# A change to a kernel

A Trainium2 kernel in raw Bass. Each change is traced through the code before it is run; then its result is given, and at the end why.

## The inputs

From the reference program:

~~~python
kernel_name = 'mk_cond_resid_d4_seqx_r2_3bbf1d'
~~~

The reference program's inputs, by name, type and shape:

~~~text
x: float32 [128, 128, 2048]
cond_128: float32 [128, 128]
fside_S_0: float32 [128]
L0_cond_weight: float32 [128, 32, 9]
L0_cond_c_weight: float32 [128, 128]
L1_cond_W0: float32 [128, 128]
L1_cond_b0: float32 [128]
L1_cond_W1: float32 [128, 128]
L1_cond_b1: float32 [128]
L1_cond_W2: float32 [128, 8]
L1_cond_b2: float32 [8]
L1_cond_weight: float32 [8, 128, 128, 1]
L1_cond_bias_k: float32 [8, 128]
L2_cond_weight: float32 [128, 32, 9]
L2_cond_c_weight: float32 [128, 128]
L3_cond_W0: float32 [128, 128]
L3_cond_b0: float32 [128]
L3_cond_W1: float32 [128, 128]
L3_cond_b1: float32 [128]
L3_cond_W2: float32 [128, 8]
L3_cond_b2: float32 [8]
L3_cond_weight: float32 [8, 128, 128, 1]
L3_cond_bias_k: float32 [8, 128]
~~~

## The kernel

This version passes the check below. Lines that stand in the diff are not repeated here, as marked.

~~~python
from contextlib import ExitStack
# ... lines 2 to 7 stand in the diff
P = 128
GROUPS = 4
CG = P // GROUPS
PH = 4
HALVES = 2
BANK = 512
PB = 2
CONV_BIAS, MIX1_BIAS, MIX3_BIAS, BIASES = (0, 1), 2, 6, 7
KIND_ORDER = (1, 2, 0, 3)
def conditioned_layers(nc, x, emb_t, eye, fside, conv_w, ctx_w, mlp, out):
    B, C, L = x.shape
    S = L // PH
    R = S // 2
    TAPS = conv_w[0].shape[0]
# ... lines 22 to 34 stand in the diff
        xph = [sb(f"xph{v}", [P, GROUPS, PB, S + 2]) for v in range(2)]
# ... lines 36 to 76 stand in the diff
        max_ready = sem("max_ready")
        mlp_dve = sem("mlp_dve")
        bias_pe = sem("bias_pe")
        bias_ready = sem("bias_ready")
        agg_pe = sem("agg_pe")
        agg_act = sem("agg_act")
        agg_dve = sem("agg_dve")
# ... lines 84 to 91 stand in the diff
        half_ready = sem("half_ready")
        mid_ready = sem("mid_ready")
        y_ready = sem("y_ready")
        mix1_loaded = sem("mix1_loaded")
        mix3_loaded = sem("mix3_loaded")
        mix1_done = sem("mix1_done")
        xph1_ready = sem("xph1_ready")
        mix3_done = sem("mix3_done")
        out_ready = sem("out_ready")
        out_stored = [sem(f"out_stored{b}") for b in range(PB)]
        def stage0(i, j):
            return j if isinstance(i, int) and i == 0 else 8 * i - 4 + j
        def stage2(n, j):
            return 8 * n + 8 + j - (4 if isinstance(n, int) and n == PAIRS - 1 else 0)
        def pipeline(eng, step):
            step(0)
            step(1)
            with eng.Fori(2, PAIRS - 2) as i:
                step(i)
            step(PAIRS - 2)
            step(PAIRS - 1)
            step(PAIRS)
        def is_front(i):
            return not (isinstance(i, int) and i >= PAIRS)
        def is_back(i):
            return not (isinstance(i, int) and i < 1)
# ... lines 118 to 146 stand in the diff
                        sp.wait_ge(mix1_done, PB * GROUPS * n)
                    else:
                        sp.wait_ge(mix3_done, PB * n)
# ... lines 150 to 166 stand in the diff
                if has(i, 1):
                    load_mix(0, i + 1)
                if is_back(i):
                    for b in range(PB):
                        sp.wait_ge(out_ready, PB * (i - 1) + b + 1)
# ... lines 172 to 220 stand in the diff
            pe.wait_ge(filled, 1)
            for m in range(2):
                pe.matmul(psum[:, m, 0, 0:B], par[m]["w0"], emb_sb, start=True, stop=True).then_inc(mlp_pe, 1)
            for m in range(2):
                pe.wait_ge(mlp_act, 1 + m)
                pe.matmul(psum[:, m, 1, 0:B], par[m]["w1"], hid[m]["h"], start=True, stop=True).then_inc(mlp_pe, 1)
            for m in range(2):
                pe.wait_ge(mlp_act, 3 + m)
                pe.matmul(psum[:, m, 2, 0:EXPERTS], hid[m]["h1"], par[m]["w2"], start=True, stop=False)
                pe.matmul(psum[:, m, 2, 0:EXPERTS], ones[0:1, 0:B], par[m]["b2"][0:1, :], start=False,
                          stop=True).then_inc(mlp_pe, 1)
# ... lines 232 to 240 stand in the diff
                for g in range(GROUPS):
                    mm = pe.matmul(psum[CG * j:CG * (j + 1), 1, 2, B * g:B * (g + 1)],
                                   par[0]["bias_k"][0:EXPERTS, CG * g:CG * (g + 1)],
# ... lines 244 to 272 stand in the diff
            def mix1(i, b):
                for g in range(GROUPS):
                    for j in range(PH):
                        mm = pe.matmul(psum[CG * j:CG * (j + 1), b, g, :], mixw[0][:, b, CG * g:CG * (g + 1)],
                                       y[0][:, j, b, :], start=True, stop=True)
                    mm.then_inc(mix1_done, 1)
            def mix3(n, b):
                for j in range(PH):
                    mm = pe.matmul(psum[:, b, j, :], mixw[1][:, b, :], y[1][:, j, b, :], start=True, stop=True)
                mm.then_inc(mix3_done, 1)
            def step(i):
                first = isinstance(i, int) and i == 0
                second = isinstance(i, int) and i == 1
                def conv_free(stage):
# ... lines 287 to 292 stand in the diff
                if is_front(i):
                    for j in range(PH):
                        def free(pos, j=j):
# ... lines 296 to 304 stand in the diff
                        conv(0, j, free)
                if is_back(i):
                    for j in range(PH):
                        def free(pos, j=j):
                            if j == 0:
                                pe.wait_ge(dif2_ready, 4 * (i - 1) + pos + 1)
                            if j >= 2:
                                conv_free(stage2(i - 1, j))(pos)
                            elif is_front(i):
                                conv_free(stage2(i - 1, j))(pos)
                            elif pos == 0:
                                pe.wait_ge(out_ready, PB * (i - 2) + j + 1)
                        conv(1, j, free)
                if is_front(i):
                    pe.wait_ge(y_ready, stage0(i, PH - 1) + 1)
                    pe.wait_ge(mix1_loaded, 16 * PB * (i + 1))
                    for b in range(PB):
# ... lines 322 to 327 stand in the diff
                    for b in range(PB):
                        if is_front(i):
                            pe.wait_ge(xph1_ready, PB * GROUPS * i + GROUPS * (b + 1))
                        mix3(i - 1, b)
# ... lines 332 to 337 stand in the diff
                    act.wait_ge(mlp_pe, 2 * layer + m + 1)
                    nc.scalar.activation(hid[m][hout], psum[:, m, layer, 0:B], ACT.Gelu,
                                         bias=par[m][bias]).then_inc(mlp_act, 1)
            for m in range(2):
# ... lines 342 to 377 stand in the diff
                if not (isinstance(i, int) and i <= 1):
                    act.wait_ge(out_ready, PB * (i - 1))
                act.wait_ge(bias_ready, 4)
                for back in range(2):
                    if is_back(i) if back else is_front(i):
                        nc.scalar.copy(bias_now[:, back], bias_table[:, bass.ds(PB * (i - back), PB), :]
                                       ).then_inc(bias_picked, 1)
                act.wait_ge(bias_picked, 1 if isinstance(i, int) and i == 0 else
                            2 * i + (0 if isinstance(i, int) and i == PAIRS else 1))
            def step(i):
# ... lines 388 to 399 stand in the diff
                    for b in range(PB):
                        for g in range(GROUPS):
                            act.wait_ge(mix1_done, PB * GROUPS * i + GROUPS * b + g + 1)
# ... lines 403 to 408 stand in the diff
                        if not (isinstance(i, int) and i == 1):
                            act.wait_ge(out_stored[b], 16 * (i - 1))
                        nc.scalar.activation(outb[:, b, :].rearrange("p (s j) -> p j s", j=PH), psum[:, b, :, :],
                                             ACT.Identity, bias=bias_now[:, 1, b, MIX3_BIAS:MIX3_BIAS + 1]
                                             ).then_inc(out_ready, 1)
            pipeline(act, step)
        @block.vector
        def _(dve):
# ... lines 417 to 449 stand in the diff
                                        ALU.add).then_inc(bias_ready, 1)
            dve.wait_ge(bias_pe, 3)
            nc.vector.tensor_copy(bias_table[:, :, MIX3_BIAS], psum[:, 0, 2, 0:B]).then_inc(bias_ready, 1)
            dve.wait_ge(bias_pe, 4)
# ... lines 454 to 486 stand in the diff
                in0, in1, op = {0: (d[0], d[2], ALU.subtract), 1: (d[1], d[2], ALU.add),
                                2: (d[2], d[1], ALU.subtract), 3: (d[1], d[3], ALU.subtract)}[kind]
                nc.vector.tensor_tensor(dif[v][:, kind].rearrange("p g b r -> p (g b) r"), in0, in1,
# ... lines 490 to 540 stand in the diff
           L3_cond_b0, L3_cond_W1, L3_cond_b1, L3_cond_W2, L3_cond_b2, L3_cond_weight, L3_cond_bias_k):
    import numpy as np
    import concourse.bacc as bacc
    from concourse.bass_utils import run_bass_kernel_spmd
    nc = bacc.Bacc("TRN2", target_bir_lowering=False, num_devices=1)
    arrays = {}
    def give(name, a):
        a = np.ascontiguousarray(a)
        arrays[name] = a
        return nc.dram_tensor(name, a.shape, mybir.dt.from_np(a.dtype), kind="ExternalInput").ap()
    def taps(w):
        w = np.asarray(w)
        o, c, k = w.shape
        return w.reshape(o // c, c, c, k).transpose(3, 2, 0, 1)
    def experts(w):
        w = np.asarray(w)
        return w[..., 0].transpose(0, 2, 1).reshape(w.shape[0], -1)
    def col(a):
        return np.asarray(a).reshape(-1, 1)
    def row(a):
        return np.asarray(a).reshape(1, -1)
    x = np.asarray(x)
    args = {
        "x": give("x", x),
        "emb_t": give("emb_t", np.asarray(cond_128).T),
        "eye": give("eye", np.eye(x.shape[1], dtype=np.float32)),
        "fside": give("fside", col(fside_S_0)),
        "conv_w": [give("conv_w0", taps(L0_cond_weight)), give("conv_w2", taps(L2_cond_weight))],
        "ctx_w": [give("ctx_w0", np.asarray(L0_cond_c_weight).T), give("ctx_w2", np.asarray(L2_cond_c_weight).T)],
        "mlp": [
            {"w0": give("w0_1", L1_cond_W0), "b0": give("b0_1", col(L1_cond_b0)), "w1": give("w1_1", L1_cond_W1),
             "b1": give("b1_1", col(L1_cond_b1)), "w2": give("w2_1", L1_cond_W2), "b2": give("b2_1", row(L1_cond_b2)),
             "experts": give("experts_1", experts(L1_cond_weight)), "bias_k": give("bias_k_1", L1_cond_bias_k)},
            {"w0": give("w0_3", L3_cond_W0), "b0": give("b0_3", col(L3_cond_b0)), "w1": give("w1_3", L3_cond_W1),
             "b1": give("b1_3", col(L3_cond_b1)), "w2": give("w2_3", L3_cond_W2), "b2": give("b2_3", row(L3_cond_b2)),
             "experts": give("experts_3", experts(L3_cond_weight)), "bias_k": give("bias_k_3", L3_cond_bias_k)},
        ],
        "out": nc.dram_tensor("out", x.shape, F32, kind="ExternalOutput").ap(),
    }
    conditioned_layers(nc, **args)
    r = run_bass_kernel_spmd(nc, [arrays], core_ids=[0])
    return r.results[0]["out"]
~~~

## The check

Each version is built for the chip and then run in the instruction-level simulator with its race detector on. The run must end, and the outputs must be finite and agree with the reference within bounds. A version can fail by a data race, a semaphore race, a deadlock, NaN or inf, wrong values, a read of memory that it has not written, or a refusal by the build. The simulator fills memory that was never written with NaN and refuses most reads of bytes that still belong to an earlier tile.

## Change 1, to the kernel above

~~~diff
--- before.py
+++ after.py
@@ -2,6 +2,7 @@
 import concourse.bass as bass
 from concourse import mybir
 F32 = mybir.dt.float32
+BF16 = mybir.dt.bfloat16
 ALU = mybir.AluOpType
 ACT = mybir.ActivationFunctionType
 AX = mybir.AxisListType
@@ -22,13 +23,17 @@
     HALO = TAPS // 2
     PAIRS = B // PB
     EXPERTS = mlp[0]["w2"].shape[1]
+    PARTS = 3
+    ROWS = PARTS * PARTS * EXPERTS + 1
+    SPLIT = EXPERTS * P * P // P
     CHUNK = 4 * BANK
-    CHUNKS = 2 * P * P // CHUNK
+    CHUNKS = P * P // CHUNK
     assert C == P and B == P and S == BANK and PB * R == BANK and TAPS == 2 * PH + 1 and PAIRS > 4
     mix_dram = [nc.dram_tensor(f"mix_dram{m}", (B, P * P), F32).ap() for m in range(2)]
+    parts_dram = [nc.dram_tensor(f"parts_dram{m}", (PARTS * EXPERTS + 1, P * P), BF16).ap() for m in range(2)]
     with ExitStack() as ctx:
-        def sb(name, shape):
-            return ctx.enter_context(nc.sbuf_tensor(name, shape, F32))
+        def sb(name, shape, dtype=F32):
+            return ctx.enter_context(nc.sbuf_tensor(name, shape, dtype))
         def sem(name):
             return ctx.enter_context(nc.semaphore(name))
         xin = sb("xin", [P, PB, L])
@@ -36,41 +41,50 @@
         dif = [sb(f"dif{v}", [P, 4, GROUPS, PB, R]) for v in range(2)]
         y = [sb(f"y{v}", [P, PH, PB, S]) for v in range(2)]
         outb = sb("outb", [P, PB, L])
-        half = sb("half", [P, 2, 2, BANK])
+        half = sb("half", [P, 2, BANK])
         mid = sb("mid", [P, 2, 2, BANK])
-        wino = [sb(f"wino{v}", [P, 4, GROUPS, PH, CG]) for v in range(2)]
+        wino = [sb(f"wino{v}", [P, 4, PH, GROUPS, CG]) for v in range(2)]
         mixw = [sb(f"mixw{m}", [P, PB, P]) for m in range(2)]
         bias_table = sb("bias_table", [P, B, BIASES])
         bias_now = sb("bias_now", [P, 2, PB, BIASES])
         psum = ctx.enter_context(nc.psum_tensor("psum", [P, HALVES, 4, BANK], F32))
         blocks = [y[v][:].rearrange("p j b s -> p (j b s)")[:, 0:3 * BANK].rearrange(
-            "p (m g j o) -> p m g j o", m=3, g=GROUPS, j=PH) for v in range(2)]
+            "p (m j g o) -> p m j g o", m=3, g=GROUPS, j=PH) for v in range(2)]
         room = [y[v][:].rearrange("p j b s -> p (j b s)")[:, 3 * BANK:] for v in range(2)]
-        experts = [dif[v][:].rearrange("p k g b r -> p (k g b r)") for v in range(2)]
-        EXP_COLS = experts[0].shape[1]
-        stage_out = outb[:]
+        flat = xph[1][:].rearrange("p g b s -> p (g b s)")
+        part = [[flat[:, (2 * q + m) * SPLIT // 2:(2 * q + m + 1) * SPLIT // 2].bitcast(BF16) for m in range(2)]
+                for q in range(PARTS)]
+        rest = [mid[:, m, :, :].rearrange("p a n -> p (a n)") for m in range(2)]
+        rows = dif[1][:].rearrange("p k g b r -> p (k g b r)").bitcast(BF16)[0:ROWS, :]
         used = [0, 0]
         def carve(v, cols):
             used[v] += cols
             return room[v][:, used[v] - cols:used[v]]
         emb_sb = carve(0, B)
-        eye_sb = carve(0, P)
+        eye_sb = carve(1, P)
         ones = carve(0, P)
         fside_sb = carve(0, 1)
         ctx_sb = [carve(0, P) for _ in range(2)]
+        eye16 = carve(1, P // 2).bitcast(BF16)
         par, hid = [], []
         for m in range(2):
             par.append({"w0": carve(1, P), "w1": carve(1, P), "w2": carve(1, EXPERTS), "b0": carve(1, 1),
                         "b1": carve(1, 1), "b2": carve(1, EXPERTS), "bias_k": carve(1, P)})
-            hid.append({"h": carve(0, P),
-                        "h1": carve(1, P), "logit": carve(0, EXPERTS), "nmax": carve(0, 1), "exp": carve(0, EXPERTS),
-                        "sum": carve(0, 1), "inv": carve(0, 1), "att": carve(0, EXPERTS), "att_t": carve(1, P)})
+            hid.append({"h": carve(0, P), "h1": carve(1, P), "nmax": carve(0, 1), "exp": carve(0, EXPERTS),
+                        "sum": carve(0, 1), "inv": carve(0, 1), "att": carve(0, EXPERTS), "att_t": carve(1, P),
+                        "part": [carve(0, EXPERTS // 2).bitcast(BF16) for _ in range(PARTS)],
+                        "rest": [carve(0, EXPERTS) for _ in range(PARTS - 1)], "rows": carve(0, ROWS),
+                        "rows_t": sb(f"att_rows_t{m}", [ROWS, P], BF16)})
         par_loaded = sem("par_loaded")
-        taps_loaded = sem("taps_loaded")
+        taps_loaded = [sem(f"taps_loaded{v}") for v in range(2)]
         taps_cleared = sem("taps_cleared")
-        experts_loaded = [sem(f"experts_loaded{v}") for v in range(2)]
-        wino_step = sem("wino_step")
-        wino_ready = sem("wino_ready")
+        experts_loaded = [sem(f"experts_loaded{m}") for m in range(2)]
+        parts_ready = sem("parts_ready")
+        parts_stored = [sem(f"parts_stored{m}") for m in range(2)]
+        rows_loaded = [sem(f"rows_loaded{m}") for m in range(2)]
+        wino_step = [sem(f"wino_step{v}") for v in range(2)]
+        wino_ready = [sem(f"wino_ready{v}") for v in range(2)]
+        dve_step = sem("dve_step")
         filled = sem("filled")
         mlp_pe = sem("mlp_pe")
         mlp_act = sem("mlp_act")
@@ -84,8 +98,7 @@
         agg_stored = [sem(f"agg_stored{v}") for v in range(2)]
         bias_picked = sem("bias_picked")
         x_loaded = sem("x_loaded")
-        phased_act = sem("phased_act")
-        phased_dve = sem("phased_dve")
+        phased = sem("phased")
         dif0_ready = sem("dif0_ready")
         dif2_ready = sem("dif2_ready")
         kind_done = sem("kind_done")
@@ -118,29 +131,39 @@
         def has(i, ahead):
             return not (isinstance(i, int) and i + ahead >= PAIRS)
         COPIES = [(p, g) for p in range(PH) for g in range(GROUPS)]
-        ACT_COPIES, DVE_COPIES = COPIES[:8], COPIES[8:]
+        LOTS = 2 * PH
         def phase_copy(p, g):
             dst = xph[0][CG * p:CG * (p + 1), g, :, 1:S + 1]
             src = xin[CG * g:CG * (g + 1), :, p:p + PH * (S - 1) + 1:PH]
             return dst, src
+        TAP_BLOCKS = [(p, j, m) for p in range(PH) for j in range(PH) for m in range(3)
+                      if 0 <= PH * (m - 1) + p - j + HALO < TAPS]
+        PAR_LOADS = 16 * (2 + 2 * 7 + 3)
+        ROW_LOADS = 16 * PARTS
         block = ctx.enter_context(nc.Block())
         @block.sync
         def _(sp):
+            for b in range(PB):
+                sp.dma_start(xin[:, b, :], x[b]).then_inc(x_loaded, 16)
             for v in range(2):
                 sp.wait_ge(taps_cleared, v + 1)
-                for p in range(PH):
-                    for j in range(PH):
-                        for m in range(3):
-                            k = PH * (m - 1) + p - j + HALO
-                            if 0 <= k < TAPS:
-                                sp.dma_start(blocks[v][CG * p:CG * (p + 1), m, :, j, :],
-                                             conv_w[v][k]).then_inc(taps_loaded, 16)
+                for p, j, m in TAP_BLOCKS:
+                    sp.dma_start(blocks[v][CG * p:CG * (p + 1), m, j, :, :],
+                                 conv_w[v][PH * (m - 1) + p - j + HALO]).then_inc(taps_loaded[v], 16)
             def load_x(n):
                 if not (isinstance(n, int) and n == 0):
-                    sp.wait_ge(phased_act, n)
-                    sp.wait_ge(phased_dve, n)
+                    sp.wait_ge(phased, n + 1)
                 for b in range(PB):
                     sp.dma_start(xin[:, b, :], x[PB * n + b]).then_inc(x_loaded, 16)
+            def store_agg(m):
+                for chunk in range(CHUNKS * m, CHUNKS * (m + 1)):
+                    sp.wait_ge(agg_act, chunk + 1)
+                    sp.wait_ge(agg_dve, chunk + 1)
+                    at = chunk * CHUNK - m * P * P
+                    sp.dma_start(mix_dram[m][:, at:at + CHUNK], outb[:, chunk % 2, :]
+                                 ).then_inc(agg_stored[chunk % 2], 16)
+                for v in range(2):
+                    sp.wait_ge(agg_stored[v], 16 * CHUNKS * (m + 1) // 2)
             def load_mix(m, n):
                 if not (isinstance(n, int) and n == 0):
                     if m == 0:
@@ -150,17 +173,9 @@
                 for b in range(PB):
                     src = mix_dram[m].rearrange("b (i o) -> b i o", i=P)
                     sp.dma_start(mixw[m][:, b, :], src[PB * n + b]).then_inc((mix1_loaded, mix3_loaded)[m], 16)
-            load_x(0)
-            for chunk in range(CHUNKS):
-                sp.wait_ge(agg_act, chunk + 1)
-                sp.wait_ge(agg_dve, chunk + 1)
-                m, at = divmod(chunk * CHUNK, P * P)
-                sp.dma_start(mix_dram[m][:, at:at + CHUNK], stage_out[:, chunk % 2, :]).then_inc(agg_stored[chunk % 2], 16)
             load_x(1)
-            for v in range(2):
-                sp.wait_ge(agg_stored[v], 16 * CHUNKS // 2)
+            store_agg(0)
             load_mix(0, 0)
-            load_mix(1, 0)
             def step(i):
                 if has(i, 2):
                     load_x(i + 2)
@@ -172,49 +187,51 @@
                         sp.dma_start(out[PB * (i - 1) + b], outb[:, b, :]).then_inc(out_stored[b], 16)
                     if has(i, 0):
                         load_mix(1, i)
+                else:
+                    store_agg(1)
+                    load_mix(1, 0)
             pipeline(sp, step)
             for b in range(PB):
                 sp.wait_ge(out_stored[b], 16 * PAIRS)
+        def weights_of(v, eng, done):
+            count = 0
+            def link(ins):
+                nonlocal count
+                count += 1
+                ins.then_inc(done, 1)
+                eng.wait_ge(done, count)
+            eng.wait_ge(par_loaded, PAR_LOADS)
+            eng.wait_ge(taps_loaded[v], 16 * len(TAP_BLOCKS))
+            before, here, after = (blocks[v][:, m].rearrange("p j g o -> p (j g o)") for m in range(3))
+            w = [wino[v][:, k].rearrange("p j g o -> p (j g o)") for k in range(4)]
+            for g in range(GROUPS):
+                link(eng.tensor_tensor(blocks[v][:, 1, :, g, :], blocks[v][:, 1, :, g, :],
+                                       eye_sb.rearrange("p (j o) -> p j o", j=PH), ALU.add))
+            link(eng.tensor_copy(w[0], before))
+            link(eng.tensor_copy(w[3], after))
+            link(eng.tensor_tensor(before, before, after, ALU.add))
+            link(eng.tensor_tensor(w[1], before, here, ALU.add))
+            link(eng.tensor_tensor(w[2], before, here, ALU.subtract))
+            link(eng.tensor_scalar(w[1], w[1], 0.5, None, ALU.mult))
+            eng.tensor_scalar(w[2], w[2], 0.5, None, ALU.mult).then_inc(wino_ready[v], 1)
         @block.gpsimd
         def _(pool):
-            pool.dma_start(emb_sb, emb_t).then_inc(par_loaded, 16)
-            pool.dma_start(eye_sb, eye).then_inc(par_loaded, 16)
-            for m in range(2):
-                for name in ("w0", "w1", "w2", "b0", "b1"):
-                    pool.dma_start(par[m][name], mlp[m][name]).then_inc(par_loaded, 16)
-                pool.dma_start(par[m]["b2"][0:1, :], mlp[m]["b2"]).then_inc(par_loaded, 16)
-                pool.dma_start(par[m]["bias_k"][0:EXPERTS, :], mlp[m]["bias_k"]).then_inc(par_loaded, 16)
-            pool.dma_start(fside_sb, fside).then_inc(par_loaded, 16)
-            for v in range(2):
-                pool.dma_start(ctx_sb[v], ctx_w[v]).then_inc(par_loaded, 16)
-            lot = 0
-            for m in range(2):
-                for at in range(0, P * P, EXP_COLS):
-                    v = lot % 2
-                    if lot >= 2:
-                        pool.wait_ge(agg_pe, (lot - 1) * EXP_COLS // CHUNK)
-                    pool.dma_start(experts[v][0:EXPERTS, :],
-                                   mlp[m]["experts"][:, at:at + EXP_COLS]).then_inc(experts_loaded[v], 16)
-                    pool.dma_start(experts[v][EXPERTS:EXPERTS + 1, :],
-                                   eye.rearrange("(a i) o -> a (i o)", a=1)[:, at:at + EXP_COLS]
-                                   ).then_inc(experts_loaded[v], 16)
-                    lot += 1
-            def middle(stage, j):
-                pool.wait_ge(half_ready, stage + 1)
-                if not (isinstance(stage, int) and stage < 2):
-                    pool.wait_ge(y_ready, stage - 1)
-                h1, h2 = half[:, j % 2, 0, :], half[:, j % 2, 1, :]
-                pool.tensor_tensor(mid[:, j % 2, 0, :], h1, h2, ALU.add).then_inc(mid_ready, 1)
-                pool.tensor_tensor(mid[:, j % 2, 1, :], h1, h2, ALU.subtract).then_inc(mid_ready, 1)
-            def step(i):
-                if is_front(i):
-                    for j in range(PH):
-                        middle(stage0(i, j), j)
-                if is_back(i):
-                    for j in range(PH):
-                        middle(stage2(i - 1, j), j)
-            pipeline(pool, step)
-        PAR_LOADS = 16 * (2 + 2 * 7 + 3)
+            for m in range(2):
+                pool.wait_ge(parts_ready, m + 1)
+                if m == 1:
+                    pool.wait_ge(agg_pe, CHUNKS)
+                for qe in range(PARTS):
+                    pool.dma_start(parts_dram[m][qe * EXPERTS:(qe + 1) * EXPERTS, :].rearrange(
+                        "k (q c) -> (k q) c", c=SPLIT), part[qe][m]).then_inc(parts_stored[m], 16)
+                pool.dma_start(parts_dram[m][PARTS * EXPERTS, :].rearrange("(i o) -> i o", i=P),
+                               eye16).then_inc(parts_stored[m], 16)
+                pool.wait_ge(parts_stored[m], 16 * (PARTS + 1))
+                for qa in range(PARTS):
+                    n = PARTS * EXPERTS + (1 if qa == PARTS - 1 else 0)
+                    pool.dma_start(rows[PARTS * EXPERTS * qa:PARTS * EXPERTS * qa + n, :],
+                                   parts_dram[m][0:n, :]).then_inc(rows_loaded[m], 16)
+                if m == 0:
+                    weights_of(1, pool, wino_step[1])
         @block.tensor
         def _(pe):
             pe.wait_ge(par_loaded, PAR_LOADS)
@@ -232,9 +249,10 @@
             for m in range(2):
                 pe.wait_ge(mlp_dve, 1 + m)
                 pe.transpose(psum[0:EXPERTS, m, 3, 0:B], hid[m]["att"], eye_sb).then_inc(mlp_pe, 1)
+                pe.transpose(psum[0:ROWS, m, 3, B:2 * B], hid[m]["rows"], eye_sb).then_inc(mlp_pe, 1)
             for v in range(2):
                 pe.matmul(psum[:, v, 0, 0:B], ctx_sb[v], emb_sb, start=True, stop=True).then_inc(bias_pe, 1)
-            pe.wait_ge(mlp_dve, 4)
+            pe.wait_ge(mlp_dve, 6)
             pe.matmul(psum[:, 0, 2, 0:B], par[1]["bias_k"][0:EXPERTS, :], hid[1]["att_t"][0:EXPERTS, :],
                       start=True, stop=True).then_inc(bias_pe, 1)
             for j in range(PH):
@@ -244,29 +262,29 @@
                                    hid[0]["att_t"][0:EXPERTS, :], start=True, stop=True)
             mm.then_inc(bias_pe, 1)
             pe.wait_ge(bias_ready, 4)
-            chunk = 0
-            for m in range(2):
-                for at in range(0, P * P, EXP_COLS):
-                    lot = m * (P * P // EXP_COLS) + at // EXP_COLS
-                    pe.wait_ge(experts_loaded[lot % 2], 32 * (lot // 2 + 1))
-                    for c in range(0, EXP_COLS, CHUNK):
-                        if chunk >= 2:
-                            pe.wait_ge(agg_act, chunk - 1)
-                            pe.wait_ge(agg_dve, chunk - 1)
-                        for k in range(4):
-                            mm = pe.matmul(psum[:, chunk % 2, k, :], hid[m]["att_t"][0:EXPERTS + 1, :],
-                                           experts[lot % 2][0:EXPERTS + 1, c + k * BANK:c + (k + 1) * BANK],
-                                           start=True, stop=True)
-                        mm.then_inc(agg_pe, 1)
-                        chunk += 1
-            pe.wait_ge(agg_act, CHUNKS)
-            pe.wait_ge(agg_dve, CHUNKS)
-            pe.wait_ge(wino_ready, 2)
+            def aggregate(m, half_free):
+                pe.wait_ge(rows_loaded[m], ROW_LOADS)
+                for c in range(CHUNKS):
+                    chunk = m * CHUNKS + c
+                    if c < 2:
+                        half_free(c)
+                    else:
+                        pe.wait_ge(agg_act, chunk - 1)
+                        pe.wait_ge(agg_dve, chunk - 1)
+                    for k in range(4):
+                        at = c * CHUNK + k * BANK
+                        mm = pe.matmul(psum[:, c % 2, k, :], hid[m]["rows_t"][:], rows[:, at:at + BANK],
+                                       start=True, stop=True)
+                    mm.then_inc(agg_pe, 1)
+                pe.wait_ge(agg_act, (m + 1) * CHUNKS)
+                pe.wait_ge(agg_dve, (m + 1) * CHUNKS)
+            aggregate(0, lambda c: None)
+            pe.wait_ge(wino_ready[0], 1)
             def conv(v, j, free):
                 for pos, kind in enumerate(KIND_ORDER):
                     free(pos)
                     for g in range(GROUPS):
-                        mm = pe.matmul(psum[CG * g:CG * (g + 1), j % 2, kind, :], wino[v][:, kind, g, j, :],
+                        mm = pe.matmul(psum[CG * g:CG * (g + 1), j % 2, kind, :], wino[v][:, kind, j, g, :],
                                        dif[v][:, kind, g, :, :].rearrange("p b r -> p (b r)"),
                                        start=True, stop=True)
                     mm.then_inc(kind_done, 1)
@@ -287,6 +305,8 @@
                     def free(pos):
                         if pos == 0:
                             pe.wait_ge(half_ready, stage - 1)
+                        if pos == 1:
+                            pe.wait_ge(mid_ready, 2 * (stage - 1))
                         if pos == 2:
                             pe.wait_ge(y_ready, stage - 1)
                     return free
@@ -296,9 +316,7 @@
                             if j == 0:
                                 pe.wait_ge(dif0_ready, 4 * i + pos + 1)
                             if j < 2 and pos == 0 and not first:
-                                if second:
-                                    pe.wait_ge(xph1_ready, GROUPS * (j + 1))
-                                else:
+                                if not second:
                                     pe.wait_ge(out_ready, PB * (i - 2) + j + 1)
                             if j >= 2:
                                 conv_free(stage0(i, j))(pos)
@@ -322,6 +340,9 @@
                         if is_back(i):
                             pe.wait_ge(y_ready, stage2(i - 1, 2 + b) + 1)
                         mix1(i, b)
+                    if not is_back(i):
+                        aggregate(1, lambda c: pe.wait_ge(xph1_ready, GROUPS * (c + 1)))
+                        pe.wait_ge(wino_ready[1], 1)
                 if is_back(i):
                     pe.wait_ge(y_ready, stage2(i - 1, PH - 1) + 1)
                     pe.wait_ge(mix3_loaded, 16 * PB * i)
@@ -332,6 +353,19 @@
             pipeline(pe, step)
         @block.scalar
         def _(act):
+            for m in range(2):
+                act.dma_start(rest[m], mlp[m]["experts"].rearrange("k (q c) -> (k q) c", c=SPLIT)
+                              ).then_inc(experts_loaded[m], 16)
+                if m == 0:
+                    act.dma_start(emb_sb, emb_t).then_inc(par_loaded, 16)
+                    act.dma_start(eye_sb, eye).then_inc(par_loaded, 16)
+                for name in ("w0", "w1", "w2", "b0", "b1"):
+                    act.dma_start(par[m][name], mlp[m][name]).then_inc(par_loaded, 16)
+                act.dma_start(par[m]["b2"][0:1, :], mlp[m]["b2"]).then_inc(par_loaded, 16)
+                act.dma_start(par[m]["bias_k"][0:EXPERTS, :], mlp[m]["bias_k"]).then_inc(par_loaded, 16)
+            act.dma_start(fside_sb, fside).then_inc(par_loaded, 16)
+            for v in range(2):
+                act.dma_start(ctx_sb[v], ctx_w[v]).then_inc(par_loaded, 16)
             act.wait_ge(par_loaded, PAR_LOADS)
             for layer, (bias, hout) in enumerate((("b0", "h"), ("b1", "h1"))):
                 for m in range(2):
@@ -342,36 +376,35 @@
                 act.wait_ge(max_ready, 1 + m)
                 nc.scalar.activation(hid[m]["exp"], psum[:, m, 2, 0:EXPERTS], ACT.Exp, bias=hid[m]["nmax"],
                                      accum_out=hid[m]["sum"]).then_inc(mlp_act, 1)
-            for chunk in range(CHUNKS):
-                act.wait_ge(agg_pe, chunk + 1)
-                if chunk >= 2:
-                    act.wait_ge(agg_stored[chunk % 2], 16 * (chunk // 2))
-                nc.scalar.copy(stage_out[:, chunk % 2, 0:2 * BANK].rearrange("p (k n) -> p k n", k=2),
-                               psum[:, chunk % 2, 0:2, :]).then_inc(agg_act, 1)
-            def copy_lot(n, lot):
+            def stage_agg(m):
+                for chunk in range(CHUNKS * m, CHUNKS * (m + 1)):
+                    act.wait_ge(agg_pe, chunk + 1)
+                    if chunk >= 2:
+                        act.wait_ge(agg_stored[chunk % 2], 16 * (chunk // 2))
+                    nc.scalar.copy(outb[:, chunk % 2, 0:2 * BANK].rearrange("p (k n) -> p k n", k=2),
+                                   psum[:, chunk % 2, 0:2, :]).then_inc(agg_act, 1)
+            def copy_lot(n, lot, last=LOTS - 1):
                 if lot == 0:
                     act.wait_ge(x_loaded, 16 * PB * (n + 1))
                     if not (isinstance(n, int) and n == 0):
                         act.wait_ge(dif0_ready, 4 * n)
-                size = len(ACT_COPIES) // PH
-                for p, g in ACT_COPIES[lot * size:(lot + 1) * size]:
+                size = len(COPIES) // LOTS
+                for p, g in COPIES[lot * size:(lot + 1) * size]:
                     dst, src = phase_copy(p, g)
                     c = nc.scalar.copy(dst, src)
-                if lot == PH - 1:
-                    c.then_inc(phased_act, 1)
-            def halves(v, stage, j):
+                if lot == last:
+                    c.then_inc(phased, 1)
+            def half_of(v, stage, j):
                 act.wait_ge(kind_done, 4 * stage + 1)
                 if not (isinstance(stage, int) and stage < 2):
                     act.wait_ge(mid_ready, 2 * (stage - 1))
                 for b in range(PB):
-                    nc.scalar.activation(half[:, j % 2, 0, b * R:(b + 1) * R], psum[:, j % 2, 1, b * R:(b + 1) * R],
-                                         ACT.Identity, bias=bias_now[:, v, b, CONV_BIAS[v]:CONV_BIAS[v] + 1])
-                act.wait_ge(kind_done, 4 * stage + 2)
-                nc.scalar.copy(half[:, j % 2, 1, :], psum[:, j % 2, 2, :]).then_inc(half_ready, 1)
-            act.wait_ge(bias_ready, 4)
-            act.wait_ge(filled, 2)
+                    a = nc.scalar.activation(half[:, j % 2, b * R:(b + 1) * R], psum[:, j % 2, 1, b * R:(b + 1) * R],
+                                             ACT.Identity, bias=bias_now[:, v, b, CONV_BIAS[v]:CONV_BIAS[v] + 1])
+                a.then_inc(half_ready, 1)
             for lot in range(PH):
-                copy_lot(0, lot)
+                copy_lot(0, lot, PH - 1)
+            stage_agg(0)
             def pick_biases(i):
                 if is_back(i):
                     act.wait_ge(xph1_ready, PB * GROUPS * i)
@@ -388,12 +421,17 @@
                 pick_biases(i)
                 if is_front(i):
                     for j in range(PH):
-                        halves(0, stage0(i, j), j)
+                        half_of(0, stage0(i, j), j)
                         if has(i, 1):
                             copy_lot(i + 1, j)
                 if is_back(i):
                     for j in range(PH):
-                        halves(1, stage2(i - 1, j), j)
+                        half_of(1, stage2(i - 1, j), j)
+                        if has(i, 1):
+                            copy_lot(i + 1, PH + j)
+                else:
+                    for j in range(PH):
+                        copy_lot(1, PH + j)
                 if is_front(i):
                     if is_back(i):
                         act.wait_ge(dif2_ready, 4 * i)
@@ -403,6 +441,8 @@
                             nc.scalar.activation(xph[1][:, g, b, 1:S + 1], psum[:, b, g, :], ACT.Identity,
                                                  bias=bias_now[:, 0, b, MIX1_BIAS + g:MIX1_BIAS + g + 1]
                                                  ).then_inc(xph1_ready, 1)
+                    if not is_back(i):
+                        stage_agg(1)
                 if is_back(i):
                     for b in range(PB):
                         act.wait_ge(mix3_done, PB * (i - 1) + b + 1)
@@ -417,33 +457,52 @@
             chain = [0]
             def link(ins):
                 chain[0] += 1
-                ins.then_inc(wino_step, 1)
-                dve.wait_ge(wino_step, chain[0])
+                ins.then_inc(dve_step, 1)
+                dve.wait_ge(dve_step, chain[0])
             for v in range(2):
-                nc.vector.memset(blocks[v].rearrange("p m g j o -> p (m g j o)"), 0.0).then_inc(taps_cleared, 1)
-            nc.vector.memset(ones, 1.0)
-            for m in range(2):
-                last = nc.vector.memset(hid[m]["att_t"][0:EXPERTS + 1, :], 1.0)
-            last.then_inc(filled, 1)
-            for v in range(2):
+                nc.vector.memset(blocks[v].rearrange("p m j g o -> p (m j g o)"), 0.0).then_inc(taps_cleared, 1)
+            nc.vector.memset(ones, 1.0).then_inc(filled, 1)
+            def clear_edges(v):
                 edge = xph[v][:].rearrange("p g b s -> p (g b) s")
-                nc.vector.memset(edge[:, :, 0:1], 0.0)
-                last = nc.vector.memset(edge[:, :, S + 1:S + 2], 0.0)
-            last.then_inc(filled, 1)
-            dve.wait_ge(filled, 2)
+                link(nc.vector.memset(edge[:, :, 0:1], 0.0))
+                link(nc.vector.memset(edge[:, :, S + 1:S + 2], 0.0))
+            clear_edges(0)
+            for m in range(2):
+                link(nc.vector.memset(hid[m]["rows"], 1.0))
+            def split(m):
+                dve.wait_ge(experts_loaded[m], 16)
+                for q in range(PARTS - 1):
+                    link(nc.vector.tensor_copy(part[q][m], rest[m]))
+                    link(nc.vector.tensor_tensor(rest[m], rest[m], part[q][m], ALU.subtract))
+                nc.vector.tensor_copy(part[PARTS - 1][m], rest[m]).then_inc(parts_ready, 1)
+            dve.wait_ge(par_loaded, PAR_LOADS)
+            link(nc.vector.tensor_copy(eye16, eye_sb))
+            split(0)
             for m in range(2):
                 dve.wait_ge(mlp_pe, 5 + m)
                 nc.vector.tensor_reduce(hid[m]["nmax"], psum[:, m, 2, 0:EXPERTS], AX.X, ALU.max,
                                         negate=True).then_inc(max_ready, 1)
             for m in range(2):
+                h = hid[m]
                 dve.wait_ge(mlp_act, 5 + m)
-                link(nc.vector.reciprocal(hid[m]["inv"], hid[m]["sum"]))
-                nc.vector.tensor_scalar(hid[m]["att"], hid[m]["exp"], hid[m]["inv"], None,
-                                        ALU.mult).then_inc(mlp_dve, 1)
-            for m in range(2):
-                dve.wait_ge(mlp_pe, 7 + m)
+                link(nc.vector.reciprocal(h["inv"], h["sum"]))
+                link(nc.vector.tensor_scalar(h["att"], h["exp"], h["inv"], None, ALU.mult))
+                left = h["att"]
+                for q in range(PARTS):
+                    link(nc.vector.tensor_copy(h["part"][q], left))
+                    if q < PARTS - 1:
+                        link(nc.vector.tensor_tensor(h["rest"][q], left, h["part"][q], ALU.subtract))
+                        left = h["rest"][q]
+                for qa in range(PARTS):
+                    for qe in range(PARTS):
+                        at = (PARTS * qa + qe) * EXPERTS
+                        last = nc.vector.tensor_copy(h["rows"][:, at:at + EXPERTS], h["part"][qa])
+                last.then_inc(mlp_dve, 1)
+            for m in range(2):
+                dve.wait_ge(mlp_pe, 8 + 2 * m)
                 nc.vector.tensor_copy(hid[m]["att_t"][0:EXPERTS, :],
                                       psum[0:EXPERTS, m, 3, 0:B]).then_inc(mlp_dve, 1)
+                nc.vector.tensor_copy(hid[m]["rows_t"][:], psum[0:ROWS, m, 3, B:2 * B]).then_inc(mlp_dve, 1)
             for v in range(2):
                 dve.wait_ge(bias_pe, v + 1)
                 nc.vector.tensor_scalar(bias_table[:, :, CONV_BIAS[v]], psum[:, v, 0, 0:B], fside_sb, None,
@@ -454,33 +513,14 @@
             nc.vector.tensor_copy(
                 bias_table[:, :, MIX1_BIAS:MIX1_BIAS + GROUPS].rearrange("p b g -> p g b"),
                 psum[:, 1, 2, :].rearrange("p (g b) -> p g b", g=GROUPS)).then_inc(bias_ready, 1)
-            for chunk in range(CHUNKS):
-                dve.wait_ge(agg_pe, chunk + 1)
-                if chunk >= 2:
-                    dve.wait_ge(agg_stored[chunk % 2], 16 * (chunk // 2))
-                nc.vector.tensor_copy(stage_out[:, chunk % 2, 2 * BANK:4 * BANK].rearrange("p (k n) -> p k n", k=2),
-                                      psum[:, chunk % 2, 2:4, :]).then_inc(agg_dve, 1)
-            taps_each = sum(0 <= PH * (m - 1) + p - j + HALO < TAPS
-                            for p in range(PH) for j in range(PH) for m in range(3))
-            for v in range(2):
-                dve.wait_ge(taps_loaded, 16 * taps_each * 2)
-                before, here, after = (blocks[v][:, m].rearrange("p g j o -> p g (j o)") for m in range(3))
-                w = [wino[v][:, k].rearrange("p g j o -> p g (j o)") for k in range(4)]
-                for g in range(GROUPS):
-                    link(nc.vector.tensor_tensor(here[:, g], here[:, g], eye_sb, ALU.add))
-                link(nc.vector.tensor_copy(w[0], before))
-                link(nc.vector.tensor_copy(w[3], after))
-                link(nc.vector.tensor_tensor(before, before, after, ALU.add))
-                link(nc.vector.tensor_tensor(w[1], before, here, ALU.add))
-                link(nc.vector.tensor_tensor(w[2], before, here, ALU.subtract))
-                link(nc.vector.tensor_scalar(w[1], w[1], 0.5, None, ALU.mult))
-                nc.vector.tensor_scalar(w[2], w[2], 0.5, None, ALU.mult).then_inc(wino_ready, 1)
-            def copy_in(n):
-                dve.wait_ge(x_loaded, 16 * PB * (n + 1))
-                for p, g in DVE_COPIES:
-                    dst, src = phase_copy(p, g)
-                    c = nc.vector.tensor_copy(dst, src)
-                c.then_inc(phased_dve, 1)
+            def stage_agg(m):
+                for chunk in range(CHUNKS * m, CHUNKS * (m + 1)):
+                    dve.wait_ge(agg_pe, chunk + 1)
+                    if chunk >= 2:
+                        dve.wait_ge(agg_stored[chunk % 2], 16 * (chunk // 2))
+                    nc.vector.tensor_copy(outb[:, chunk % 2, 2 * BANK:4 * BANK].rearrange("p (k n) -> p k n", k=2),
+                                          psum[:, chunk % 2, 2:4, :]).then_inc(agg_dve, 1)
+            weights_of(0, dve, wino_step[0])
             def sums(v, kind, ready):
                 a = xph[v][:].rearrange("p g b s -> p (g b) s")
                 d = [a[:, :, q:q + 2 * R - 1:2] for q in range(4)]
@@ -490,51 +530,64 @@
                                         op).then_inc(ready, 1)
             def outputs(v, stage, j):
                 o = y[v][:, j]
+                h, u, w = half[:, j % 2, :], mid[:, j % 2, 0, :], mid[:, j % 2, 1, :]
+                k0, k2, k3 = (psum[:, j % 2, k, :] for k in (0, 2, 3))
+                dve.wait_ge(kind_done, 4 * stage + 2)
+                dve.wait_ge(half_ready, stage + 1)
+                if not (isinstance(stage, int) and stage < 2):
+                    dve.wait_ge(y_ready, stage - 1)
+                nc.vector.tensor_tensor(u, k2, h, ALU.add).then_inc(mid_ready, 1)
+                nc.vector.tensor_tensor(w, h, k2, ALU.subtract).then_inc(mid_ready, 1)
                 dve.wait_ge(kind_done, 4 * stage + 3)
                 dve.wait_ge(mid_ready, 2 * stage + 1)
-                nc.vector.tensor_tensor(o[:, :, 0:S:2], psum[:, j % 2, 0, :].rearrange("p (b r) -> p b r", b=PB),
-                                        mid[:, j % 2, 0, :].rearrange("p (b r) -> p b r", b=PB), ALU.add)
+                nc.vector.tensor_tensor(o[:, :, 0:S:2], k0.rearrange("p (b r) -> p b r", b=PB),
+                                        u.rearrange("p (b r) -> p b r", b=PB), ALU.add)
                 dve.wait_ge(kind_done, 4 * stage + 4)
                 dve.wait_ge(mid_ready, 2 * stage + 2)
-                nc.vector.tensor_tensor(o[:, :, 1:S:2], mid[:, j % 2, 1, :].rearrange("p (b r) -> p b r", b=PB),
-                                        psum[:, j % 2, 3, :].rearrange("p (b r) -> p b r", b=PB),
-                                        ALU.subtract).then_inc(y_ready, 1)
-            copy_in(0)
-            dve.wait_ge(phased_act, 1)
-            dve.wait_ge(phased_dve, 1)
-            dve.wait_ge(agg_pe, CHUNKS)
+                nc.vector.tensor_tensor(o[:, :, 1:S:2], w.rearrange("p (b r) -> p b r", b=PB),
+                                        k3.rearrange("p (b r) -> p b r", b=PB), ALU.subtract).then_inc(y_ready, 1)
+            dve.wait_ge(x_loaded, 16 * PB)
+            for p, g in COPIES[len(COPIES) // 2:]:
+                dst, src = phase_copy(p, g)
+                last = nc.vector.tensor_copy(dst, src)
+            last.then_inc(phased, 1)
+            stage_agg(0)
+            dve.wait_ge(phased, 2)
             for kind in KIND_ORDER:
                 sums(0, kind, dif0_ready)
-            dve.wait_ge(dif0_ready, 4)
-            copy_in(1)
+            split(1)
+            def first_sums2(n):
+                dve.wait_ge(xph1_ready, PB * GROUPS * (n + 1))
+                if not (isinstance(n, int) and n == 0):
+                    dve.wait_ge(kind_done, 4 * stage2(n - 1, PH - 1) + 4)
+                sums(1, KIND_ORDER[0], dif2_ready)
             def step(i):
                 if is_front(i):
                     for j in range(PH):
-                        if is_back(i):
-                            if j == 0:
-                                dve.wait_ge(xph1_ready, PB * GROUPS * i)
-                            sums(1, KIND_ORDER[j], dif2_ready)
                         if j == 0 and is_back(i):
                             dve.wait_ge(mix1_done, PB * GROUPS * i)
                         outputs(0, stage0(i, j), j)
+                        if is_back(i) and j < PH - 1:
+                            sums(1, KIND_ORDER[j + 1], dif2_ready)
                 else:
-                    dve.wait_ge(xph1_ready, PB * GROUPS * i)
-                    for kind in KIND_ORDER:
+                    for kind in KIND_ORDER[1:]:
                         sums(1, kind, dif2_ready)
-                for j in range(PH):
-                    if has(i, 1):
-                        if j == 0:
-                            dve.wait_ge(phased_act, i + 2)
-                            dve.wait_ge(phased_dve, i + 2)
-                            dve.wait_ge(kind_done, 4 * stage0(i, PH - 1) + 4)
-                        sums(0, KIND_ORDER[j], dif0_ready)
-                    if is_back(i):
+                if is_back(i):
+                    for j in range(PH):
                         if j == 0 and not (isinstance(i, int) and i == 1):
                             dve.wait_ge(mix3_done, PB * (i - 1))
                         outputs(1, stage2(i - 1, j), j)
-                if has(i, 2):
-                    dve.wait_ge(dif0_ready, 4 * (i + 2))
-                    copy_in(i + 2)
+                if has(i, 1):
+                    dve.wait_ge(phased, i + 3)
+                    dve.wait_ge(kind_done, 4 * stage0(i, PH - 1) + 4)
+                    for kind in KIND_ORDER:
+                        sums(0, kind, dif0_ready)
+                if is_front(i):
+                    if not is_back(i):
+                        stage_agg(1)
+                        dve.wait_ge(rows_loaded[1], ROW_LOADS)
+                        clear_edges(1)
+                    first_sums2(i)
             pipeline(dve, step)
 def kernel(x, cond_128, fside_S_0, L0_cond_weight, L0_cond_c_weight, L1_cond_W0, L1_cond_b0, L1_cond_W1, L1_cond_b1,
            L1_cond_W2, L1_cond_b2, L1_cond_weight, L1_cond_bias_k, L2_cond_weight, L2_cond_c_weight, L3_cond_W0,
~~~

### Trace

1. Inventory, in diff order.
- Header: BF16, ROWS, SPLIT, CHUNKS now per mix, DRAM `parts_dram`.
- Buffers: `half` loses a dim, `wino`/`blocks` become (j g o). `part` lies over `xph[1]`, `rest` over `mid`, `rows` over `dif[1]`. Carves move, and `rows_t` is new.
- Semaphores: per-v taps and wino, `parts_*`, `rows_loaded`, `dve_step`, one `phased`.
- sync: x[0] first, `store_agg(m)`, the second aggregate moved into step 0.
- gpsimd: parts round trip and `weights_of(1)`; `middle` removed.
- tensor: `rows` transposes, `aggregate(0)` early, `aggregate(1)` after the first mix1.
- scalar: parameter loads, `half_of`, eight copy lots.
- vector: `split`, att parts, mids read from PSUM, `first_sums2`, late `clear_edges(1)`.

2. Shapes. `rest[m]` has 2*512 = 1024 columns, and its load has SPLIT = 128*EXPERTS columns, so EXPERTS = 8 and ROWS = 73. `part` uses 6*512 = 3072 of 4*2*514 = 4112 words. `rows` is 8192 words, or 16384 bf16 = P*P. Room 0 carves 128+128+1+256+2*248 = 1009 and room 1 carves 192+2*658 = 1508, each under 2560. CHUNKS = 8 per mix. The shapes fit.

3. Do the row orders agree? `rows_t` row (3*qa+qe)*8+e holds attention part qa. `rows` partition 24*qa+8*qe+e holds expert part qe. Row 72 is 1.0 from the memset of `hid[m]["rows"]`, against `eye16` loaded as the 25th row for qa = 2. They agree. Both matmul operands are bf16, and the output is fp32, 512 columns, one bank. The removed ones row of `att_t` has no reader left, since every read takes `[0:EXPERTS]`.

4. Startup counts. `mlp_pe` goes 2, 4, 6, then 7..10. The vector wait `8 + 2 * m` gives 8 and 10, after both transposes into bank 3 of half m. `mlp_dve` reaches 2, then 6; tensor waits 6. `bias_ready` 4 precedes `aggregate(0)`, so PSUM is free then.

5. Wino weights. Taps are [k, 32, 4, 32], and the destination `blocks[v][..., m, j, :, :]` is [32, 4, 32]. The identity is added per g over (j, o). Conv reads `wino[v][:, kind, j, g, :]`. Every dependent op is linked on its own semaphore, including on gpsimd, where the Trainium skill says consecutive instructions are no barrier between the cores. Tensor waits `wino_ready[0]` before conv 0 and `wino_ready[1]` after `aggregate(1)`.

6. Can `phased`, raised by two engines, be met by the wrong pair? Before value 2 there is one increment from scalar (lot 3 of n = 0) and one from vector. The next comes from `copy_lot(1, 7)`, which needs x_loaded 64; `load_x(1)` itself waits phased 2. So 2 means both. Later, `load_x(2)` waits 3, and vector waits `i + 3`. That is closed by these counts.

7. Conv stages. For stage s, pos 0 waits half_ready s-1, pos 1 waits mid_ready 2*(s-1), pos 2 waits y_ready s-1: banks 1, 2, then 0 and 3 of stage s-2 have been read. `half_of` waits mid_ready 2*(s-1) before reusing `half`. Vector raises mid twice per stage and waits 2s+1, 2s+2. For i = 1, the dropped xph1_ready wait is covered by `aggregate(1)`, which ends with agg_act and agg_dve 16.

8. The second aggregate. c = 0 waits xph1_ready 4 and c = 1 waits 8, so scalar has drained each half. Chunk 8 staging waits agg_stored[0] 64, which is chunks 0, 2, 4, 6. `load_mix(1, 0)` follows the store waits. Sync first waits mix1_done 8 in `load_mix(0, 1)`, which comes before `aggregate(1)`: no cycle. `rows` for m = 1 is loaded after `pool.wait_ge(agg_pe, CHUNKS)`, so the old rows have been read.

9. The overlay of `part` on `xph[1]`. Writers: `split(1)` on vector writes `part[q][1]`, flat columns 512-1023, 1536-2047, 2560-3071. Reader: `pool.dma_start(parts_dram[m]..., part[qe][m])`, issued after parts_ready 2, agg_pe 8 and `weights_of(1)`, finished at parts_stored[1] = 64. Next writers: scalar in step 0, `nc.scalar.activation(xph[1][:, g, b, 1:S + 1], ...)`, and `clear_edges(1)`. For g = 0, b = 1 scalar writes columns 515-1026, inside `part[0][1]`.

10. Question: does anything make scalar's step 0 write wait for those DMA reads? `clear_edges(1)` has `dve.wait_ge(rows_loaded[1], ROW_LOADS)`, which follows parts_stored[1]. Scalar's write has only `act.wait_ge(mix1_done, ...)`; its `dif2_ready` wait is inside `if is_back(i)`, false at i = 0.

11. Indirect paths. mix1_done comes from tensor's mix1(0), which waits y_ready 4 and mix1_loaded 32. y_ready comes from vector, which has passed `split(1)` but waited on nothing from gpsimd after rows_loaded[0]. mix1_loaded comes from sync after `store_agg(0)`. Scalar's other step 0 waits are kind_done, mid_ready, x_loaded, dif0_ready and bias_picked. Tensor's `rows_loaded[1]` and `wino_ready[1]` waits come after mix1(0). So program order after `split(1)` orders the write after the parts were made, not after the DMA read them. parts_stored[1] is waited on only by gpsimd.

12. Timing probably puts the DMA first, since four conv stages lie between. That is distance, not order: the Trainium skill's DMA page gives the completion semaphore as the ordering available, and scalar holds none here.

13. Remaining places: `rest` over `mid` is used by vector alone after the load, before the first outputs. `first_sums2(0)` writes `dif[1]` after agg_pe 16. y[0] startup data is consumed before y_ready 1. These close.

14. Forecast: the build and the counts look sound, no deadlock appears, and the values should agree. One fault stands on every schedule: scalar's first write into `xph[1]` is unordered against gpsimd's DMA reads of `part[q][1]`. The race detector should report that.

Verdict before the run: it fails with a data race (chance of passing: 17 in 100).

### Result

The version failed with a data race.

~~~text
RaceCondition: Single-core race (core 0)
WRITE(xph1) without proper synchronization with prior op READ(xph1) that updates parts_stored1 to 16, but this WRITE only waited on parts_stored1 >= 0. The prior op is SDMA packets on SWDGE queue 0 (qPoolDynamic) engines 0,1,2,3,4,5,6,7,8,9,10,11,12,13,14,15 (#7 on engine 0).
Prior Instruction I-345 :  PL DMACopy wait:S[agg_pe]>=8 out=[dt.bfloat16@parts_dram1_set:[[1024, 128], [1, 1024]]] in=[dt.bfloat16@xph1_set+1024:[[8224, 128], [1, 1024]]] queue=qPoolDynamic mode=Copy oob_is_err=True cce_op=AluOpType.bypass single_packet=False ant_dge_precooked=False  update:S[parts_stored1]+=16
Current Instruction I-1684 : ACT Activation wait:S[mix1_done]>=1 out=[dt.float32@xph1_set+1:[[4112, 128], [1, 512]]] in=[dt.float32@psum_set:[[4096, 128], [1, 512]], dt.float32@bias_now_set+2:[[28, 128], [1, 1]], 1, 0] func=ActivationFunctionType.Identity  update:S[xph1_ready]++1
~~~

## Trying a fix

Steps 10 and 11 found this. I-345 is the gpsimd store of `part[0][1]`: offset 1024 in bf16 is column 512, and it raises `parts_stored1`. I-1684 is scalar's step 0 activation into `xph[1]`, holding `mix1_done` only. Scalar must wait for the fourth store, 16 * (PARTS + 1).

~~~diff
--- before.py
+++ after.py
@@ -436,4 +436,6 @@
                     if is_back(i):
                         act.wait_ge(dif2_ready, 4 * i)
+                    else:
+                        act.wait_ge(parts_stored[1], 16 * (PARTS + 1))
                     for b in range(PB):
                         for g in range(GROUPS):
~~~

Four DMAs raise `parts_stored[1]` to exactly 64, so the wait covers every read of `part[q][1]` before scalar writes. No cycle arises: gpsimd reaches them through `parts_ready` 2, `agg_pe` 8 and `weights_of(1)`, none of which needs scalar's step 0 writes. `clear_edges(1)` is already ordered by `rows_loaded[1]`, and `y[1]`, `dif[1]` and `outb` appear covered. A second fault hidden by the first remains the main risk. Chance of passing: 80 in 100.

The patched version passed the check.

The run confirms that scalar's step 0 wait removes the reported race and brings no deadlock and no later failure in the check; the patched version was not run on a chip. It cures the fault and keeps the whole change. It gives up one overlap: scalar's first `xph[1]` writes can no longer start before gpsimd has finished `weights_of(1)` and the stores behind it.

## Why change 1 failed

The rule is that a compute instruction may overwrite staging bytes only if its engine is ordered after the completion of the DMA that reads them. It comes from the message and from the Trainium skill's DMA page, which gives the completion semaphore as the ordering available. Before change 1, `xph[1]` held no staging.

On a chip a late store would send activations into `parts_dram[1]`; scalar's long path makes the good order likely, but that is not run.

The trace in hindsight. The forecast was right, and steps 9 to 11 decided it. Step 9's example, b = 1 at columns 515-1026, is a true overlap; the message names the earlier write, b = 0, whose last column, 512, is also the first of `part[0][1]`. Three details are inexact without changing the finding: step 9's columns 1024-1026 lie past `part[0][1]`, in `part[1][0]`, step 11's list of scalar's step 0 waits leaves out `bias_ready`, which vector raises at startup; and step 7 gives the `conv_free` waits for every stage, while `conv(0, j)` with j below 2, and `conv(1, j)` with j below 2 in the last step, do not use them and from step 2 on wait on `out_ready` instead. The patched version keeps the rest of the change and passes, which supports the closures in steps 2 to 8 and 13 in the simulator only.

To carry over. When a change stages data in a buffer that a later phase writes, check that every engine with a first write there, not just one of them, waits directly or through a chain for the DMA reads of the staging to finish.
